# A change to a kernel

A Trainium2 kernel in raw Bass. Each change is traced through the code before it is run; then its result is given, and at the end why.

## The inputs

From the reference program:

~~~python
kernel_name = 'mk_seq_preln_d1_jaxref_r8_92be91'
_drawn_inputs = setup_inputs
def setup_inputs(seed: int=0):
    np.random.seed(seed)
    _w = jnp.asarray
    def _L0_attn_setup():
        import jax, jax.numpy as jnp
        import numpy as np
        B, L, D = (2, 256, 256)
        H, HK = (32, 8)
        HD = D // H
        W = 128
        key = jax.random.key(seed)
        ks = jax.random.split(key, 5)
        s = 1.0 / np.sqrt(D).astype(np.float32)
        return {'x': jax.random.normal(ks[0], (B, L, D), jnp.float32), 'wq': jax.random.normal(ks[1], (D, D), jnp.float32) * s, 'wk': jax.random.normal(ks[2], (D, HK * HD), jnp.float32) * s, 'wv': jax.random.normal(ks[3], (D, HK * HD), jnp.float32) * s, 'wo': jax.random.normal(ks[4], (D, D), jnp.float32) * s}
    _L0_attn_in = _L0_attn_setup()
    def _L0_ffn_setup():
        import jax, jax.numpy as jnp
        import numpy as np
        E, TOPK, H, I, NSH = (8, 2, 256, 640, 2)
        B, S = (2, 128)
        key = jax.random.key(seed)
        ks = jax.random.split(key, 8)
        sc = 0.02
        return {'x': jax.random.normal(ks[0], (B, S, H), dtype=jnp.float32), 'w_router': jax.random.normal(ks[1], (E, H), dtype=jnp.float32), 'wg': jax.random.normal(ks[2], (E, I, H), dtype=jnp.float32) * sc, 'wu': jax.random.normal(ks[3], (E, I, H), dtype=jnp.float32) * sc, 'wd': jax.random.normal(ks[4], (E, H, I), dtype=jnp.float32) * sc, 'sg': jax.random.normal(ks[5], (NSH, I, H), dtype=jnp.float32) * sc, 'su': jax.random.normal(ks[6], (NSH, I, H), dtype=jnp.float32) * sc, 'sd': jax.random.normal(ks[7], (NSH, H, I), dtype=jnp.float32) * sc}
    _L0_ffn_in = _L0_ffn_setup()
    _d = {'L0_attn_x': _L0_attn_in['x'], 'L0_attn_wq': _L0_attn_in['wq'], 'L0_attn_wk': _L0_attn_in['wk'], 'L0_attn_wv': _L0_attn_in['wv'], 'L0_attn_wo': _L0_attn_in['wo'], 'L0_ffn_w_router': _L0_ffn_in['w_router'], 'L0_ffn_wg': _L0_ffn_in['wg'], 'L0_ffn_wu': _L0_ffn_in['wu'], 'L0_ffn_wd': _L0_ffn_in['wd'], 'L0_ffn_sg': _L0_ffn_in['sg'], 'L0_ffn_su': _L0_ffn_in['su'], 'L0_ffn_sd': _L0_ffn_in['sd']}
    _x0 = _d['L0_attn_x']
    _d['L0_attn_x'] = jax.random.normal(jax.random.fold_in(jax.random.key(seed), 1), (2, 1024, 256), dtype=_x0.dtype)
    del _x0
    return _d
def setup_inputs(seed=0):
    import zlib
    import numpy as np
    out = dict(_drawn_inputs(seed))
    spreads = {}
    factors = {'L0_ffn_w_router': 3.41, 'L0_ffn_wg': 2.991, 'L0_ffn_wu': 2.963, 'L0_ffn_wd': 2.961}
    for name, (base, spread) in spreads.items():
        noise = np.random.default_rng([zlib.crc32(name.encode()), seed]).standard_normal(out[name].shape)
        drawn = base * np.exp(spread * noise) if base else spread * noise
        out[name] = jnp.asarray(drawn.astype(out[name].dtype))
    for name, factor in factors.items():
        out[name] = (out[name] * factor).astype(out[name].dtype)
    return out
~~~

## The kernel

This version passes the check below. Parts that the changes do not touch are left out, as marked.

~~~python
from contextlib import ExitStack
import numpy as np
import concourse.bass as bass
from concourse import mybir
P = 128
B, L, D = 2, 1024, 256
T = B * L
NT = T // P
H, KV, HD = 32, 8, 8
REP = H // KV
BAND = 128
E, TOPK, I, NSH = 8, 2, 640, 2
KD = D // P
KI = I // P
NC = 4
CT = T // NC
TPC = CT // P
NG = B * KV
# ... lines 19 to 24 left out
PARTS = 3
ROWS = PARTS * PARTS * HD
# ... lines 27 to 31 left out
AX = mybir.AxisListType.X
# ... lines 33 to 36 left out
ds = bass.ds
QC, KT = L // 512, L // P
# ... lines 39 to 43 left out
FIRST = 1
RING = 24
LAG = 3
def unit_of(c):
    return c // REP
def last_group(u):
    return (u * REP + REP - 1) // GROUP
def masked_tiles(u):
    qc, kt = divmod(u, KT)
    return [(qt - qc * TPC, qt == kt) for qt in (kt, kt + 1) if qc * TPC <= qt < (qc + 1) * TPC]
# ... lines 54 to 62 left out
def build(nc, x, wq, wk, wv, wo, wr, wexp, wsh, out):
    q_scr = nc.dram_tensor("q_scr", [PARTS, NG, HD, REP * L], BF16).ap()
    k_scr = nc.dram_tensor("k_scr", [PARTS, NG * HD, L], BF16).ap()
    shift_scr = nc.dram_tensor("shift_scr", [NG, SHIFT_ROWS, REP * KT, P], BF16).ap()
    o_scr = nc.dram_tensor("o_scr", [QC, NG, REP, 2 * HD, CT], F32).ap()
    xn_scr = nc.dram_tensor("xn_scr", [T + P, D], F32).ap()
    ctx = ExitStack()
    with ctx:
        def sb(name, shape, dt=F32):
            return ctx.enter_context(nc.sbuf_tensor(name, shape, dt))[tuple(slice(None) for _ in shape)]
        def sem(name):
            return ctx.enter_context(nc.semaphore(name))
        xres = sb("xres", [P, NT, D])
        x2T = sb("x2T", [P, KD, T])
        ident = sb("ident", [P, P])
        stats = sb("stats", [P, TPC, 6])
        meanvar = sb("meanvar", [P, TPC, 2])
        rstd = sb("rstd", [P, TPC])
        wo_sb = sb("wo_sb", [P, KD, D])
        wr_sb = sb("wr_sb", [P, KD, E])
# ... lines 83 to 103 left out
        before = sb("before", [P, P], BF16)
        onesb = sb("onesb", [P, P], BF16)
        WEXP = KD * 2 * I + KI * D
        arena = sb("arena", [P, E * WEXP])
        top = [0]
        def carve(n):
            a = arena[:, top[0]:top[0] + n]
            top[0] += n
            assert top[0] <= E * WEXP, top[0]
            return a
        wshare = sb("wshare", [P, NSH, WEXP])
        prob = carve(RING * 512).rearrange("p (c q) -> p c q", c=RING)
        ring_end = top[0]
        top[0] = 0
        xn1 = carve(2 * TPC * D).rearrange("p (s t d) -> p s t d", s=2, d=D)
        x1T = carve(2 * KD * CT).rearrange("p (s k t) -> p s k t", s=2, k=KD)
# ... lines 120 to 125 stand in the diff
        numer = carve(KD * CT).rearrange("p (k t) -> p k t", k=KD)
        denom = carve(KD * CT).rearrange("p (k t) -> p k t", k=KD)
        xnc = carve(TPC * D).rearrange("p (t d) -> p t d", d=D)
        xTc = carve(KD * CT).rearrange("p (k t) -> p k t", k=KD)
        hsh = carve(HR * CT).rearrange("p (s t) -> p s t", s=HR)
        gsh = carve(2 * CT).rearrange("p (s t) -> p s t", s=2)
        last_hsh = x2T[:, 0, 0:HR * CT].rearrange("p (s t) -> p s t", s=HR)
        last_gsh = xres[:, 0:TPC, :].rearrange("p t d -> p (t d)").rearrange("p (s t) -> p s t", s=2)
        pos_hot = xres[:, TPC:3 * TPC, :].rearrange("p t d -> p (t d)").rearrange("p (t q) -> p t q", t=NT)
        tile_hot = x2T[:, 1, 0:2 * NT * NTILE].rearrange("p (t v j) -> p t v j", t=NT, v=2)
        top[0] = ring_end
        wq_sb = carve(KD * D).rearrange("p (k n) -> p k n", k=KD)
        wk_sb = carve(KD * KV * HD).rearrange("p (k n) -> p k n", k=KD)
        wv_sb = carve(KD * KV * HD).rearrange("p (k n) -> p k n", k=KD)
        vaug = carve(NG * KT * 32).rearrange("p (g t c) -> p g t c", g=NG, t=KT)
        vst = carve(2 * KT * 32).rearrange("p (s t c) -> p s t c", s=2, t=KT)
        qst = carve(2 * REP * L // 2).bitcast(BF16).rearrange("p (s h q) -> p s h q", s=2, h=REP)
        kst = carve(2 * L // 2).bitcast(BF16).rearrange("p (s k) -> p s k", s=2)
        assert top[0] <= FAR * WEXP
        top[0] = FAR * WEXP
        bandmask = carve((2 * KT - 1) * P)
        maxjunk = carve(2 * L).rearrange("p (s k) -> p s k", s=2)
        assert top[0] >= FAR * WEXP + 2 * KD * CT
        rowmax = carve(REP * KT)
        headsum = carve(2 * 32 // 2).bitcast(BF16).rearrange("p (w c) -> p w c", w=2)
        squares = carve(2 * 3 * CT // 2).bitcast(BF16).rearrange("p (s m t) -> p s m t", s=2, m=3)
        norms = carve(NC)
        norm = carve(1)
        norm_row = carve(6)
        flag = carve(1).bitcast(I32)
        shift_by = carve(1)
        ones_row = carve(P)
        shift = carve(SHIFT_ROWS * P // 2).bitcast(BF16).rearrange("p (a q) -> p a q", a=SHIFT_ROWS)
        zero = carve(D)
        top[0] = E * WEXP - QC * 512
        osb = carve(QC * 512).rearrange("p (s q) -> p s q", s=QC)
        wall = arena[:, :].rearrange("p (e n) -> p e n", e=E)
        top_w = [0]
        def carve_w(*shape):
            n = int(np.prod(shape))
            a = wshare[:, :, :].rearrange("p j n -> p (j n)")[:, top_w[0]:top_w[0] + n]
            top_w[0] += n
            assert top_w[0] <= NSH * WEXP
            return a
        xsb = carve_w(2, D).rearrange("p (s d) -> p s d", s=2)
        xsT = carve_w(2, KD, P).rearrange("p (s k t) -> p s k t", s=2, k=KD)
# ... lines 172 to 175 left out
        ps = ctx.enter_context(nc.psum_tensor("ps", [P, 8, 512], F32))[:, :, :]
        w_in, const = sem("w_in"), sem("const")
        dve_step, pool_step = sem("dve_step"), sem("pool_step")
        a_xn, a_tp, a_xT, a_proj, a_v, a_vsb = (sem(n) for n in ("a_xn", "a_tp", "a_xT", "a_proj", "a_v", "a_vsb"))
        a_p0, a_rem, a_p1, a_p2 = (sem(n) for n in ("a_p0", "a_rem", "a_p1", "a_p2"))
        qk_stored = [sem("qk_stored0"), sem("qk_stored1")]
        shift_stored = sem("shift_stored")
        m_in, m_scores, m_free, m_t, m_shift = (sem(n) for n in ("m_in", "m_scores", "m_free", "m_t", "m_shift"))
        m_step = sem("m_step")
        st_in = [sem("st_in0"), sem("st_in1")]
        s_ready, s_free, masked, p_free, acc_free = (sem(n) for n in ("s_ready", "s_free", "masked", "p_free", "acc_free"))
        v_staged = sem("v_staged")
        o_stored = [sem("o_stored0"), sem("o_stored1")]
        c_in, c_oT, c_proj, c_xn, c_kept, c_tp = (sem(n) for n in ("c_in", "c_oT", "c_proj", "c_xn", "c_kept", "c_tp"))
        c_xT, c_xTc, c_lg, c_lsb = (sem(n) for n in ("c_xT", "c_xTc", "c_lg", "c_lsb"))
        r_exp, r_sel, r_rank, r_hot, r_table, r_tiles, r_index = (sem(n) for n in (
            "r_exp", "r_sel", "r_rank", "r_hot", "r_table", "r_tiles", "r_index"))
        wsh_in, wexp_lo, wexp_hi = sem("wsh_in"), sem("wexp_lo"), sem("wexp_hi")
        s_gu, s_act, s_hid, s_down, s_out = (sem(n) for n in ("s_gu", "s_act", "s_hid", "s_down", "s_out"))
        e_in = [sem("e_in0"), sem("e_in1")]
        e_tx, e_xT, e_gu, e_act, e_hid, e_th, e_hT, e_mm, e_y = (sem(n) for n in (
            "e_tx", "e_xT", "e_gu", "e_act", "e_hid", "e_th", "e_hT", "e_mm", "e_y"))
        row_out = [sem(f"row_out{c}") for c in range(NC)]
# ... lines 199 to 210 stand in the diff
        C_DVE = 1 + TPC + 2 * TPC + 1 + TPC - 1
        QK_STORE = 16 * 3
        STACK_IN = 16 * 2 * PARTS
        PAIR_IN = STACK_IN + 16
        block = ctx.enter_context(nc.Block())
        def wait_apart(eng, what, value):
            eng.wait_ge(what, value)
            eng.sem_inc(apart, 1)
        def layernorm(eng, src, dst, base, n0, xn_done, round_):
            n = n0
            for t in range(TPC):
                nc.vector.bn_stats(stats[:, t, :], src(t)).then_inc(dve_step, 1)
                n += 1
            for t in range(TPC):
                wait_apart(eng, dve_step, base + n0 + t + 1)
                nc.vector.bn_aggr(meanvar[:, t, :], stats[:, t, :]).then_inc(dve_step, 1)
                n += 1
            eng.wait_ge(dve_step, base + n)
            nc.vector.tensor_scalar(rstd[:, :], meanvar[:, :, 1], EPS, None, ALU.add).then_inc(ln_var, 1)
            eng.wait_ge(ln_sd, round_)
            nc.vector.reciprocal(rstd[:, :], rstd[:, :]).then_inc(dve_step, 1)
            n += 1
            eng.wait_ge(dve_step, base + n)
            for t in range(TPC):
                last = nc.vector.tensor_scalar(dst(t), src(t), meanvar[:, t, 0:1], rstd[:, t:t + 1],
                                               ALU.subtract, ALU.mult)
                if t < TPC - 1:
                    last.then_inc(dve_step, 1)
                    n += 1
            last.then_inc(xn_done, 1)
            return n
        @block.sync
        def _(sp):
# ... lines 244 to 256 stand in the diff
                             .rearrange("(p x) q -> p (x q)", p=P),
                             zero.bitcast(BF16)[:, 0:512]).then_inc(shift_stored, 16)
# ... lines 259 to 297 stand in the diff
                    sp.dma_start(o_scr[qc, ds(n, 1), h, :, :].rearrange("o r t -> (o r) t"),
                                 osb[32 * h:32 * h + 2 * HD, qc, :]).then_inc(o_stored[qc], 16)
            def pair_io(it, last):
                for s in range(2):
                    n = it * 2 + s
                    store_acc(n, 0)
                    if not last:
# ... lines 305 to 312 stand in the diff
                b, qc = divmod(c, QC)
                for k in range(KD):
                    for part, dst in ((0, numer), (1, denom)):
                        n0 = b * KV + k * (KV // 2)
                        sp.dma_start(dst[:, k, :], o_scr[qc, n0:n0 + KV // 2, :, part * HD:(part + 1) * HD, :]
                                     .rearrange("n h d t -> (n h) d t")).then_inc(c_in, 16)
            sp.wait_ge(o_stored[0], 16 * REP * KV + FIRST)
            load_sums(0)
            pair_io(NG // 2 - 1, True)
            for c in range(1, NC):
                b, qc = divmod(c, QC)
                sp.wait_ge(o_stored[qc], 16 * REP * KV * (b + 1) + FIRST)
# ... lines 325 to 327 left out
            for qc in range(QC):
                sp.wait_ge(o_stored[qc], 16 * REP * NG + FIRST)
            for e in range(FAR):
                sp.dma_start(wall[:, e, :], wexp[e]).then_inc(wexp_lo, 16)
            def store_rows(c):
                sp.wait_ge(s_out, c * TPC + TPC + FIRST)
                sp.dma_start(out[c * CT:(c + 1) * CT, :].rearrange("(t p) d -> p t d", p=P),
                             xres[:, c * TPC:(c + 1) * TPC, :]).then_inc(row_out[c], 16)
            for c in range(NC - 1):
                store_rows(c)
            sp.wait_ge(c_lsb, NC + FIRST)
            sp.wait_ge(c_kept, 16 * NC + FIRST)
            for e in range(FAR, E):
                sp.dma_start(wall[:, e, :], wexp[e]).then_inc(wexp_hi, 16)
            store_rows(NC - 1)
            sp.wait_ge(e_added, 16 * NTILE)
        @block.gpsimd
        def _(pool):
            n = [0]
            def step(ins):
                n[0] += 1
                ins.then_inc(pool_step, 1)
# ... lines 350 to 356 stand in the diff
                step(nc.gpsimd.affine_select(out=headsum[:, w, :], in_=headsum[:, w, :], compare_op=ALU.is_ge, fill=0.0,
                                             base=0, pattern=[[-rows, 32]], channel_multiplier=1))
                nc.gpsimd.affine_select(out=headsum[:, w, :], in_=headsum[:, w, :], compare_op=ALU.is_ge, fill=0.0,
                                        base=rows - 1, pattern=[[rows, 32]], channel_multiplier=-1) \
                    .then_inc(first_const, 1)
            step(nc.gpsimd.memset(vaug[:, :, :, :], 0.0))
            nc.gpsimd.memset(vaug[:, :, :, HD:2 * HD], 1.0).then_inc(first_const, 1)
            nc.gpsimd.memset(qst[:, :, :, :].bitcast(F32), 0.0).then_inc(const, 1)
            nc.gpsimd.memset(kst[:, :, :], 1.0).then_inc(const, 1)
            nc.gpsimd.memset(ones_row[:, :], 1.0).then_inc(const, 1)
            step(nc.gpsimd.memset(before[:, :], 1.0))
            nc.gpsimd.affine_select(out=before[:, :], in_=before[:, :], compare_op=ALU.is_gt, fill=0.0, base=0,
                                    pattern=[[1, P]], channel_multiplier=-1).then_inc(const, 1)
            nc.gpsimd.memset(onesb[:, :], 1.0).then_inc(const, 1)
            nc.gpsimd.iota(steps[:, :], [[1, NTILE]], base=0, channel_multiplier=0,
                           allow_small_or_imprecise_dtypes=True).then_inc(const, 1)
            nc.gpsimd.iota(row_no[:, :], [[0, NTILE]], base=0, channel_multiplier=1,
                           allow_small_or_imprecise_dtypes=True).then_inc(const, 1)
            nc.gpsimd.iota(column[:, :], [[1, P]], base=0, channel_multiplier=0,
                           allow_small_or_imprecise_dtypes=True).then_inc(const, 1)
            nc.gpsimd.iota(token_less_T[:, :], [[P, NT]], base=-T, channel_multiplier=1,
                           allow_small_or_imprecise_dtypes=True).then_inc(const, 1)
            nc.gpsimd.iota(tile_starts[:, :], [[P, NTILE + 1]], base=0, channel_multiplier=0,
                           allow_small_or_imprecise_dtypes=True).then_inc(const, 1)
            nc.gpsimd.iota(prio[:, :, :], [[0, NT], [-1, E]], base=E, channel_multiplier=0,
                           allow_small_or_imprecise_dtypes=True).then_inc(const, 1)
            wide = (2 * KT - 1) * P
            step(nc.gpsimd.memset(bandmask[:, :], MASKED))
            step(nc.gpsimd.affine_select(out=bandmask[:, :], in_=bandmask[:, :], compare_op=ALU.is_gt, fill=0.0,
                                         base=(KT - 1) * P, pattern=[[-1, wide]], channel_multiplier=1))
            nc.gpsimd.affine_select(out=bandmask[:, :], in_=bandmask[:, :], compare_op=ALU.is_ge, fill=0.0,
                                    base=BAND - (KT - 1) * P, pattern=[[1, wide]], channel_multiplier=-1) \
                .then_inc(band_ready, 1)
            with pool.Fori(0, NG) as n_:
                for u in range(UNITS):
                    for qt, own in masked_tiles(u):
                        wait_apart(pool, s_free, n_ * NGR + (2 + last_group(u) + 1))
                        c0 = u * REP % RING
                        ap = prob[:, c0:c0 + REP, qt * P:(qt + 1) * P]
                        last = nc.gpsimd.affine_select(
                            out=ap, in_=ap, compare_op=ALU.is_ge if own else ALU.is_gt, fill=0.0, base=0,
                            pattern=[[0, REP], [-1 if own else 1, P]], channel_multiplier=1 if own else -1)
                        last.then_inc(masked, 1)
            def stage(dst, src, n):
                nc.gpsimd.tensor_copy(dst, src).then_inc(now_ix, 1)
                wait_apart(pool, now_ix, n)
            def gather(j, p, n):
                stage(now_from[:, p:p + 1], slot_from[:, ds(j, 1)], n)
# ... lines 405 to 407 left out
            def add(j, p, n):
                pool.wait_ge(e_y, j + 1 + FIRST)
                stage(now_to[:, p:p + 1], slot_to[:, ds(j, 1)], n)
# ... lines 411 to 415 left out
            pool.wait_ge(c_kept, 16 * NC + FIRST)
            pool.wait_ge(padded, 32)
            pool.wait_ge(r_index, 2)
            pool.wait_ge(s_down, NC)
# ... lines 420 to 424 left out
            for c in range(NC):
                pool.wait_ge(row_out[c], 16)
            with pool.Fori(0, NTILE // 2 - 2) as i:
# ... lines 428 to 430 left out
                    gather(j + 4, p, i * 4 + (p * 2 + 5))
                    add(j, p, i * 4 + (p * 2 + 6))
            for j in range(NTILE - 4, NTILE):
                add(j, j % 2, NTILE + j + 1)
        @block.scalar
        def _(act):
            act.sem_inc(s_free, 2)
# ... lines 438 to 459 stand in the diff
            act.sem_inc(p_free, UNITS)
            with act.Fori(0, NG) as n:
                for k, (c, m) in enumerate(GROUPS):
                    back, u = freed_by(k)
                    act.wait_ge(p_free, n * UNITS + (UNITS * (1 - back) + u + 1))
                    act.wait_ge(s_ready, n * NGR + (k + 1))
                    nc.scalar.activation(
                        prob[:, c % RING:c % RING + m, :], ps[:, 3 * (k % 2):3 * (k % 2) + m, :], ACT.Exp,
                        bias=shift_by[:, 0:1], scale=SCALE).then_inc(s_free, 1)
            def x2_out(c):
                act.wait_ge(c_tp, c + 1)
                for k in range(KD):
                    nc.scalar.copy(x2T[:, k, ds(c * CT, CT)], ps[:, 6 + k, :]).then_inc(c_xT, 1)
                act.dma_start(xn_scr[ds(c * CT, CT), :].rearrange("(t p) d -> p t d", p=P), xnc).then_inc(c_kept, 16)
            STEPS = NSH * KI
            def shared(c, more):
                for q in range(STEPS):
# ... lines 477 to 480 left out
                    if more and q == 1:
                        root(c + (NC + 2))
                    if more and q == 4:
                        x2_out(c + 1)
            root(NC + 1)
            x2_out(0)
            with act.Fori(0, NC - 1) as c:
                shared(c, True)
            act.wait_ge(c_lsb, NC + FIRST)
            nc.scalar.activation(rt[:, 0, :, :], logits[:, :, :], ACT.Exp, scale=-1.0).then_inc(r_exp, 1)
            act.wait_ge(row_out[0], 16)
            shared(NC - 1, False)
            def xT_out(j, p):
                act.wait_ge(e_tx, j + 1)
                nc.scalar.copy(xsT[:, p, :, :], ps[:, 7, 0:D].rearrange("p (k t) -> p k t", k=KD)).then_inc(e_xT, 1)
# ... lines 496 to 500 left out
            with act.Fori(0, NTILE // 2 - 1) as i:
# ... lines 502 to 504 left out
                    xT_out(j + 1, 1 - p)
            gate(NTILE - 2, 0)
            xT_out(NTILE - 1, 1)
            gate(NTILE - 1, 1)
        @block.vector
        def _(dve):
            dve.sem_inc(m_free, 2)
            dve.sem_inc(a_p1, 3)
# ... lines 513 to 542 stand in the diff
            nc.vector.reduce_max(norm[0:96, :], norms[0:96, :], AX).then_inc(u_norm, 1)
            dve.wait_ge(u_row, 1)
            nc.vector.reduce_max(norm_row[0:1, 0:1], ps[0:1, 7, 0:64], AX)
            nc.vector.reduce_max(norm_row[0:1, 1:2], ps[0:1, 7, 64:96], AX).then_inc(u_step, 1)
            dve.wait_ge(u_step, 1)
            nc.vector.tensor_tensor(norm_row[0:1, 2:3], norm_row[0:1, 0:1], norm_row[0:1, 1:2], ALU.mult) \
                .then_inc(u_step, 1)
            dve.wait_ge(u_step, 2)
# ... lines 551 to 560 left out
            base = NC * A_DVE
            dve.wait_ge(u_flag, 2)
            with dve.If(dve.value_load(flag[0:1, 0:1], min_val=0, max_val=1) > 0):
                dve.wait_ge(band_ready, 1)
                with dve.Fori(0, NG) as g:
                    for q in range(REP * KT):
                        wait_apart(dve, m_scores, g * (REP * KT) + (q + 1) + FIRST)
                        w0 = (KT - 1 - q % KT) * P
                        nc.vector.tensor_tensor_reduce(
                            out=maxjunk[:, q % 2, :], in0=ps[:, 2 * (q % 2):2 * (q % 2) + 2, :].rearrange("p b n -> p (b n)"),
                            in1=bandmask[:, w0:w0 + L], scale=1.0, scalar=-3.0e38, op0=ALU.add, op1=ALU.max,
# ... lines 572 to 574 left out
                    nc.vector.tensor_scalar(shift[0:REP * KT, 0, :], ps[0:REP * KT, 7, 0:P], -1.0, None, ALU.mult) \
                        .then_inc(m_step, 1)
                    dve.wait_ge(m_step, g + 1)
                    nc.vector.scalar_tensor_tensor(out=shift[0:REP * KT, 1, :], in0=ps[0:REP * KT, 7, 0:P], scalar=-1.0,
                                                   in1=shift[0:REP * KT, 0, :], op0=ALU.mult, op1=ALU.subtract) \
                        .then_inc(m_shift, 1)
            def stage_values(g, s):
                nc.vector.tensor_copy(vst[:, s, :, :], vaug[:, ds(g, 1), :, :].rearrange("p o t c -> p (o t) c")) \
                    .then_inc(v_staged, 1)
            def pair_out(g, s, more):
                for qc in range(QC):
                    dve.wait_ge(p_free, g * UNITS + (UNITS + (qc + 1) * KT))
                    dve.wait_ge(o_stored[qc], g * (16 * REP) + FIRST)
# ... lines 588 to 592 left out
            with dve.Fori(0, NG // 2 - 1) as it:
                for s in range(2):
                    pair_out(it * 2 + s, s, True)
            def x_rows(c, t):
                return xres[:, ds(c * TPC + t, 1), :].rearrange("p o d -> p (o d)")
# ... lines 598 to 603 left out
            def new_rows(c):
                n = 1
                for t in range(TPC):
# ... lines 607 to 612 left out
                n = layernorm(dve, lambda t: x_rows(c, t), lambda t: xnc[:, t, :], c * C_DVE + first_base, n, c_xn,
                              c + (NC + 1))
                assert n == C_DVE, (n, C_DVE)
            def xT_copy(c):
                dve.wait_ge(c_tp, c + 1)
                dve.wait_ge(c_xT, c * KD + KD)
# ... lines 619 to 666 left out
            m1, m2, top, wsum, w1, w2, slot0, slot1 = (per_t[:, i] for i in range(8))
# ... lines 668 to 687 left out
            def place():
# ... lines 689 to 697 left out
                link(nc.vector.tensor_tensor(pre, scan[a], total, ALU.subtract))
                ntile, end0, end1, start = (per_e[:, i] for i in range(4))
                link(nc.vector.tensor_tensor(cmp[:, 0:NT, :].rearrange("p k e -> p e k"),
                                             scan[a][:, NT - 1].unsqueeze(2).to_broadcast([P, E, NT]),
                                             tile_starts[:, 0:NT].unsqueeze(1).to_broadcast([P, E, NT]), ALU.is_gt))
                link(nc.vector.reduce_sum(ntile, cmp[:, 0:NT, :].rearrange("p k e -> p e k"), AX))
# ... lines 704 to 710 left out
                link(nc.vector.tensor_tensor(start, ends[a], ntile, ALU.subtract))
                link(nc.vector.tensor_scalar(start, start, float(P), None, ALU.mult))
                link(nc.vector.tensor_tensor(pre, pre, start.unsqueeze(1).to_broadcast([P, NT, E]), ALU.add))
                link(nc.vector.tensor_tensor(pre, pre, rank, ALU.add))
                for slot, one in ((slot0, first), (slot1, second)):
                    link(nc.vector.tensor_tensor(eq, pre, one, ALU.mult))
                    link(nc.vector.reduce_sum(slot, eq, AX))
                link(nc.vector.tensor_tensor(cmp[:, :, :], ends[a].unsqueeze(1).to_broadcast([P, NTILE, E]),
                                             steps[:, :].unsqueeze(2).to_broadcast([P, NTILE, E]), ALU.is_le))
                link(nc.vector.reduce_sum(tile_ef[:, :], cmp[:, :, :], AX))
                link(nc.vector.tensor_scalar(tile_ef[:, :], tile_ef[:, :], float(E - 1), None, ALU.min))
                nc.vector.tensor_copy(tile_e[:, :], tile_ef[:, :]).then_inc(r_tiles, 1)
            def slot_rows(k):
                slot, w, tiles = (slot0, slot1)[k], (w1, w2)[k], wsum
                over_tiles = lambda v, n: v.unsqueeze(2).to_broadcast([P, NT, n])
# ... lines 726 to 730 left out
                link(nc.vector.tensor_tensor(from_tile[:, :, :], over_tiles(slot, NTILE + 1),
                                             tile_starts[:, :].unsqueeze(1).to_broadcast([P, NT, NTILE + 1]), ALU.is_ge))
                link(nc.vector.reduce_sum(tiles, from_tile[:, :, 1:], AX))
                link(nc.vector.scalar_tensor_tensor(out=slot, in0=tiles, scalar=-float(P), in1=slot, op0=ALU.mult, op1=ALU.add))
                link(nc.vector.tensor_tensor(tile_hot[:, :, 1, :], from_tile[:, :, 0:NTILE], from_tile[:, :, 1:],
                                             ALU.subtract))
                nc.vector.tensor_tensor(pos_hot, column[:, :].unsqueeze(1).to_broadcast([P, NT, P]),
                                        slot.unsqueeze(2).to_broadcast([P, NT, P]), ALU.is_equal).then_inc(r_hot, 1)
# ... lines 739 to 750 left out
            shared(NC - 1, False, select, place, slot_rows, slot_table)
# ... lines 752 to 760 left out
            def y_out(j, p):
                dve.wait_ge(e_mm, j + 1)
                wait_apart(dve, y_free, j + 1)
                nc.vector.tensor_scalar(ysb[:, p, :], ps[:, 6, 0:D], slot_w[:, ds(j, 1)], None, ALU.mult).then_inc(e_y, 1)
            up(0, 0)
            with dve.Fori(0, NTILE // 2 - 1) as i:
                for p in range(2):
                    j = i * 2 + p
                    hT_out(j, p)
                    up(j + 1, 1 - p)
                    y_out(j, p)
            hT_out(NTILE - 2, 0)
            up(NTILE - 1, 1)
            y_out(NTILE - 2, 0)
            hT_out(NTILE - 1, 1)
# ... lines 776 to 813 stand in the diff
            pe.wait_ge(const, N_CONST)
            nc.tensor.matmul(ps[:, 7, 128:129], ones_row[0:1, :], norm_row[0:1, 5:6], start=True, stop=True) \
                .then_inc(u_shift, 1)
            pe.wait_ge(u_bias, 1)
            pe.wait_ge(a_p2, NC * 3)
            with pe.If(pe.value_load(flag[0:1, 0:1], min_val=0, max_val=1) > 0):
                with pe.Fori(0, NG) as n:
                    pe.wait_ge(m_in, n * STACK_IN + STACK_IN)
                    for h in range(REP):
                        for qt in range(KT):
# ... lines 824 to 831 stand in the diff
                    nc.tensor.transpose(ps[0:REP * KT, 7, 0:P], rowmax[:, :], ident[:, :]).then_inc(m_t, 1)
                pe.wait_ge(m_shift, NG + FIRST)
            def scores(n, s, half, k):
                if k == 0:
                    pe.wait_ge(st_in[s], half * PAIR_IN + PAIR_IN)
                pe.wait_ge(s_free, n * NGR + (k + 1))
                c0, m = GROUPS[k]
                for c in range(c0, c0 + m):
                    u, h = divmod(c, REP)
                    qc, kt = divmod(u, KT)
                    last = nc.tensor.matmul(ps[:, 3 * (k % 2) + c - c0, :], kst[:, s, kt * P:(kt + 1) * P],
                                            qst[:, s, h, qc * 512:(qc + 1) * 512], start=True, stop=True)
                last.then_inc(s_ready, 1)
            def values(n, s, u):
                qc, kt = divmod(u, KT)
# ... lines 847 to 851 left out
                if kt == 0:
                    pe.wait_ge(acc_free, n * QC + (qc + 1))
                for h in range(REP):
                    last = nc.tensor.matmul(ps[32 * h:32 * h + 32, 6 + qc, :], vst[:, s, kt, :],
                                            prob[:, (u * REP + h) % RING, :], start=(kt == 0), stop=(kt == KT - 1))
                last.then_inc(p_free, 1)
            def pair(n, half, s, last):
                u = 0
                for k in range(NGR):
                    ahead = k + LAG
                    if ahead < NGR:
                        scores(n, s, half, ahead)
                    elif not last:
                        scores(n + 1, 1 - s, half + s, ahead - NGR)
# ... lines 866 to 870 left out
            with pe.Fori(0, NG // 2 - 1) as it:
# ... lines 872 to 875 left out
            pe.wait_ge(acc_free, 2 + NG * QC)
            def project(c):
                pe.wait_ge(c_oT, c + 1)
                pe.wait_ge(c_lsb, c + FIRST)
                for t in range(TPC):
                    for k in range(KD):
                        last = nc.tensor.matmul(ps[:, 6 + t // 2, t % 2 * D:(t % 2 + 1) * D],
                                                numer[:, k, t * P:(t + 1) * P], wo_sb[:, k, :],
                                                start=(k == 0), stop=(k == KD - 1))
                    if t % 2:
                        last.then_inc(c_proj, 1)
            def transpose_rows(c):
                pe.wait_ge(c_xn, c + 1)
                for k in range(KD):
                    for t in range(TPC):
                        last = nc.tensor.transpose(ps[:, 6 + k, t * P:(t + 1) * P], xnc[:, t, k * P:(k + 1) * P],
                                                   ident[:, :])
                last.then_inc(c_tp, 1)
            def router(c):
                pe.wait_ge(c_xTc, c + 1)
                for t in range(TPC):
                    for k in range(KD):
                        last = nc.tensor.matmul(ps[:, 6, t * E:(t + 1) * E], xTc[:, k, t * P:(t + 1) * P],
                                                wr_sb[:, k, :], start=(k == 0), stop=(k == KD - 1))
# ... lines 900 to 920 left out
            def shared_down(c, q, more):
                if q == 0:
                    pe.wait_ge(s_out, c * TPC + FIRST)
# ... lines 924 to 952 left out
            pe.wait_ge(wsh_in, 16 * NSH)
# ... lines 954 to 956 left out
            pe.wait_ge(s_out, NC * TPC + FIRST)
# ... lines 958 to 962 left out
            def routed_xT(j, p, half):
                pe.wait_ge(e_in[p], half * 16 + 16)
# ... lines 965 to 1043 left out
~~~

## The check

Each version is built for the chip and then run in the instruction-level simulator with its race detector on. The run must end, and the outputs must be finite and agree with the reference within bounds. A version can fail by a data race, a semaphore race, a deadlock, NaN or inf, wrong values, a read of memory that it has not written, or a refusal by the build. The simulator fills memory that was never written with NaN and refuses most reads of bytes that still belong to an earlier tile.

## Change 1, to the kernel above

~~~diff
--- before.py
+++ after.py
@@ -120,6 +120,9 @@
         rem = carve(2 * 3 * CT).rearrange("p (s m t) -> p s m t", s=2, m=3)
         parts = carve(2 * 3 * PARTS * CT // 2).bitcast(BF16).rearrange("p (s m a t) -> p s m a t", s=2, m=3, a=PARTS)
         assert top[0] <= ring_end
+        top[0] = 0
+        gqst = carve(REP * L // 2).bitcast(BF16).rearrange("p (h q) -> p h q", h=REP)
+        gkst = carve(L // 2).bitcast(BF16)
         FAR = 6
         HR = 3
         top[0] = FAR * WEXP
@@ -199,12 +202,13 @@
         e_added, y_free, now_ix, padded = sem("e_added"), sem("y_free"), sem("now_ix"), sem("padded")
         apart = sem("apart")
         ln_var, ln_sd = sem("ln_var"), sem("ln_sd")
-        first_const, zero_ready, x_half = sem("first_const"), sem("zero_ready"), [sem("x_half0"), sem("x_half1")]
+        first_const, zero_ready, ident_ready = sem("first_const"), sem("zero_ready"), sem("ident_ready")
+        x_in = [sem(f"x_in{c}") for c in range(NC)]
         a_sq, a_norm, u_norm, u_top, u_root, u_row, u_bias, u_flag = (sem(n) for n in (
             "a_sq", "a_norm", "u_norm", "u_top", "u_root", "u_row", "u_bias", "u_flag"))
         u_shift, u_step, a_normax = sem("u_shift"), sem("u_step"), sem("a_normax")
         band_ready = sem("band_ready")
-        N_FIRST = 5
+        N_FIRST = 4
         N_CONST = 11
         A_LN = 2 * TPC + 1 + TPC - 1
         A_DVE = A_LN
@@ -244,13 +248,9 @@
             for one in (*qk_stored, m_scores, shift_stored, *o_stored, c_proj, c_kept, m_shift, s_hid, s_out, e_xT,
                         e_hid, e_hT, e_y, a_vsb, a_normax, c_lsb):
                 sp.sem_inc(one, FIRST)
-            for b in range(B):
-                sp.dma_start(xres[:, b * KT:(b + 1) * KT, :],
-                             x[b * L:(b + 1) * L, :].rearrange("(t p) d -> p t d", p=P)).then_inc(x_half[b], 16)
-            for dst, w in ((wq_sb, wq), (wk_sb, wk), (wv_sb, wv), (wo_sb, wo), (wr_sb, wr)):
-                sp.dma_start(dst, w.rearrange("(k p) n -> p k n", p=P)).then_inc(w_in, 16)
-            for j in range(NSH):
-                sp.dma_start(wshare[:, j, :], wsh[j]).then_inc(wsh_in, 16)
+            for c in range(NC):
+                sp.dma_start(xres[:, c * TPC:(c + 1) * TPC, :],
+                             x[c * CT:(c + 1) * CT, :].rearrange("(t p) d -> p t d", p=P)).then_inc(x_in[c], 16)
             sp.wait_ge(zero_ready, 1)
             for n in range(2):
                 sp.dma_start(shift_scr[n * 8:(n + 1) * 8].rearrange("n a r q -> (n a r) q")
@@ -259,39 +259,47 @@
             for rows in (xn_scr, out):
                 sp.dma_start(rows[T:T + P, :], zero).then_inc(padded, 16)
             q_rows = q_scr.rearrange("a n d (h l) -> a (n d h) l", l=L)
-            with sp.Fori(0, B) as b:
-                for qc in range(QC):
-                    for m in range(3):
-                        sp.wait_ge(a_p2, (b * QC + qc) * 3 + m + 1)
-                        rows = (q_rows[:, ds(b * (H * HD) + m * P, P), qc * CT:(qc + 1) * CT] if m < 2 else
-                                k_scr[:, ds(b * (KV * HD), KV * HD), qc * CT:(qc + 1) * CT])
-                        r = P if m < 2 else KV * HD
-                        sp.dma_start(rows.rearrange("a r t -> r a t"), parts[0:r, qc, m, :, :]).then_inc(qk_stored[qc], 16)
+            def load_stack(n, q_dst, k_dst, sems):
+                for r in range(PARTS):
+                    sp.dma_start(q_dst[r * 24:(r + 1) * 24, :, :],
+                                 q_scr[:, ds(n, 1)].rearrange("a o d x -> (o a) d x")).then_inc(sems, 16)
+                    sp.dma_start(k_dst[r * 24:(r + 1) * 24, :],
+                                 k_scr[r, ds(n * HD, HD), :].unsqueeze(0).to_broadcast([PARTS, HD, L])) \
+                        .then_inc(sems, 16)
+            for c in range(NC):
+                b, qc = divmod(c, QC)
+                for m in range(3):
+                    sp.wait_ge(a_p2, c * 3 + m + 1)
+                    r0, r = (b * (H * HD) + m * P, P) if m < 2 else (b * (KV * HD), KV * HD)
+                    rows = (q_rows if m < 2 else k_scr)[:, r0:r0 + r, qc * CT:(qc + 1) * CT]
+                    sp.dma_start(rows.rearrange("a r t -> r a t"), parts[0:r, qc, m, :, :]).then_inc(qk_stored[qc], 16)
+                if c == QC:
+                    for n in range(QC):
+                        sp.wait_ge(qk_stored[n], QK_STORE + FIRST)
+                    sp.wait_ge(const, N_CONST)
+                    for n in range(2):
+                        load_stack(n, qst[:, n], kst[:, n], st_in[n])
+            for j in range(NSH):
+                sp.dma_start(wshare[:, j, :], wsh[j]).then_inc(wsh_in, 16)
             for qc in range(QC):
                 sp.wait_ge(qk_stored[qc], B * QK_STORE + FIRST)
             sp.wait_ge(shift_stored, 32 + FIRST)
-            sp.wait_ge(const, N_CONST)
-            def load_stack(n, s, sems):
-                for r in range(PARTS):
-                    sp.dma_start(qst[r * 24:(r + 1) * 24, s, :, :],
-                                 q_scr[:, ds(n, 1)].rearrange("a o d x -> (o a) d x")).then_inc(sems, 16)
-                    sp.dma_start(kst[r * 24:(r + 1) * 24, s, :],
-                                 k_scr[r, ds(n * HD, HD), :].unsqueeze(0).to_broadcast([PARTS, HD, L])) \
-                        .then_inc(sems, 16)
             sp.wait_ge(u_flag, 1)
             with sp.If(sp.value_load(flag[0:1, 0:1], min_val=0, max_val=1) > 0):
                 with sp.Fori(0, NG) as n:
                     sp.wait_ge(m_scores, n * (REP * KT) + FIRST)
-                    load_stack(n, 0, m_in)
+                    load_stack(n, gqst, gkst, m_in)
                     sp.wait_ge(m_shift, n + 1 + FIRST)
                     sp.dma_start(shift_scr[ds(n, 1)].rearrange("o a r q -> r (o a) q"), shift[0:REP * KT, :, :]) \
                         .then_inc(shift_stored, 16)
                 sp.wait_ge(shift_stored, 32 + 16 * NG + FIRST)
                 sp.wait_ge(m_scores, NG * REP * KT + FIRST)
-            def load_pair(n, s):
-                load_stack(n, s, st_in[s])
+            def load_shift(n, s):
                 sp.dma_start(qst[ROWS:ROWS + SHIFT_ROWS, s, :, :],
                              shift_scr[ds(n, 1)].rearrange("o a (h t) q -> (o a) h (t q)", h=REP)).then_inc(st_in[s], 16)
+            def load_pair(n, s):
+                load_stack(n, qst[:, s], kst[:, s], st_in[s])
+                load_shift(n, s)
             def store_acc(n, qc):
                 sp.wait_ge(acc_free, n * QC + (2 + qc + 1))
                 for h in range(REP):
@@ -305,8 +313,8 @@
                         sp.wait_ge(s_ready, n * NGR + NGR)
                         load_pair(n + 2, s)
                     store_acc(n, 1)
-            load_pair(0, 0)
-            load_pair(1, 1)
+            load_shift(0, 0)
+            load_shift(1, 1)
             with sp.Fori(0, NG // 2 - 1) as it:
                 pair_io(it, False)
             def load_sums(c):
@@ -350,7 +358,7 @@
                 pool.wait_ge(pool_step, n[0])
             step(nc.gpsimd.memset(ident[:, :], 0.0))
             nc.gpsimd.affine_select(out=ident[:, :], in_=ident[:, :], compare_op=ALU.not_equal, fill=1.0, base=0,
-                                    pattern=[[-1, P]], channel_multiplier=1).then_inc(first_const, 1)
+                                    pattern=[[-1, P]], channel_multiplier=1).then_inc(ident_ready, 1)
             nc.gpsimd.memset(zero[:, :], 0.0).then_inc(zero_ready, 1)
             step(nc.gpsimd.memset(headsum[:, :, :], 1.0))
             for w, rows in enumerate((REP * HD, HD)):
@@ -438,22 +446,32 @@
             def root(n):
                 act.wait_ge(ln_var, n)
                 nc.scalar.activation(rstd[:, :], rstd[:, :], ACT.Sqrt).then_inc(ln_sd, 1)
-            with act.Fori(0, B) as b:
-                for qc in range(QC):
-                    root(b * QC + (qc + 1))
-                for qc in range(QC):
-                    c = b * QC + qc
-                    act.wait_ge(a_tp, c + 1)
-                    for k in range(KD):
-                        nc.scalar.copy(x1T[:, qc, k, :], ps[:, k, :]).then_inc(a_xT, 1)
-                    act.wait_ge(qk_stored[qc], b * QK_STORE + FIRST)
-                    for m in range(3):
-                        r = P if m < 2 else KV * HD
-                        act.wait_ge(a_proj, c * 3 + m + 1)
-                        nc.scalar.copy(parts[0:r, qc, m, 0, :], ps[0:r, 2 + m, :])
-                        nc.scalar.activation(squares[0:r, qc, m, :], ps[0:r, 2 + m, :], ACT.Square).then_inc(a_p0, 1)
-                        act.wait_ge(a_rem, c * 3 + m + 1)
-                        nc.scalar.copy(parts[0:r, qc, m, 1, :], rem[0:r, qc, m, :]).then_inc(a_p1, 1)
+            def xT1_out(c):
+                act.wait_ge(a_tp, c + 1)
+                for k in range(KD):
+                    nc.scalar.copy(x1T[:, c % 2, k, :], ps[:, k, :]).then_inc(a_xT, 1)
+            def first_parts(c):
+                qc = c % QC
+                act.wait_ge(qk_stored[qc], c // QC * QK_STORE + FIRST)
+                for m in range(3):
+                    r = P if m < 2 else KV * HD
+                    act.wait_ge(a_proj, c * 3 + m + 1)
+                    nc.scalar.copy(parts[0:r, qc, m, 0, :], ps[0:r, 2 + m, :]).then_inc(a_p0, 1)
+                    act.wait_ge(a_p0, c * 3 + m + 1)
+                    nc.scalar.activation(squares[0:r, qc, m, :], parts[0:r, qc, m, 0, :], ACT.Square).then_inc(a_sq, 1)
+                    act.wait_ge(a_rem, c * 3 + m + 1)
+                    nc.scalar.copy(parts[0:r, qc, m, 1, :], rem[0:r, qc, m, :]).then_inc(a_p1, 1)
+            for dst, w in ((wq_sb, wq), (wk_sb, wk), (wv_sb, wv), (wo_sb, wo), (wr_sb, wr)):
+                act.dma_start(dst, w.rearrange("(k p) n -> p k n", p=P)).then_inc(w_in, 16)
+            root(1)
+            root(2)
+            xT1_out(0)
+            for c in range(NC):
+                first_parts(c)
+                if c + 1 < NC:
+                    xT1_out(c + 1)
+                if c + 2 < NC:
+                    root(c + 3)
             act.wait_ge(u_top, 1)
             nc.scalar.activation(norm_row[0:1, 3:4], norm_row[0:1, 2:3], ACT.Sqrt).then_inc(u_root, 1)
             act.wait_ge(u_bias, 1)
@@ -513,30 +531,32 @@
             dve.sem_inc(acc_free, 2)
             dve.sem_inc(y_free, 2)
             nc.vector.memset(squares[KV * HD:P, :, 2, :], 0.0).then_inc(first_const, 1)
-            dve.wait_ge(x_half[0], 16)
-            dve.wait_ge(x_half[1], 16)
+            def norm1(c):
+                dve.wait_ge(x_in[c], 16)
+                layernorm(dve, lambda t: xres[:, c * TPC + t, :], lambda t: xn1[:, c % 2, t, :], c * A_LN, 0, a_xn, c + 1)
+            def last_parts(c):
+                b, qc = divmod(c, QC)
+                for m in range(3):
+                    r = P if m < 2 else KV * HD
+                    dve.wait_ge(a_p0, c * 3 + m + 1)
+                    nc.vector.tensor_tensor(rem[0:r, qc, m, :], ps[0:r, 2 + m, :], parts[0:r, qc, m, 0, :],
+                                            ALU.subtract).then_inc(a_rem, 1)
+                    dve.wait_ge(a_p1, c * 3 + (m + 1 + 3))
+                    nc.vector.tensor_tensor(parts[0:r, qc, m, 2, :], rem[0:r, qc, m, :], parts[0:r, qc, m, 1, :],
+                                            ALU.subtract).then_inc(a_p2, 1)
+                dve.wait_ge(a_v, c + 1)
+                nc.vector.tensor_copy(vaug[:, b * KV:(b + 1) * KV, qc * TPC:(qc + 1) * TPC, 0:HD],
+                                      ps[:, 5, 0:TPC * KV * HD].rearrange("p (t g d) -> p g t d", t=TPC, g=KV)) \
+                    .then_inc(a_vsb, 1)
+                dve.wait_ge(a_norm, c + 1)
+                nc.vector.reduce_max(norms[0:96, c:c + 1], ps[0:96, 6, :], AX).then_inc(a_normax, 1)
+            norm1(0)
+            norm1(1)
             dve.wait_ge(first_const, N_FIRST)
-            with dve.Fori(0, B) as b:
-                for qc in range(QC):
-                    c = b * QC + qc
-                    layernorm(dve, lambda t: xres[:, ds(c * TPC + t, 1), :].rearrange("p o d -> p (o d)"),
-                              lambda t: xn1[:, qc, t, :], b * (QC * A_LN), qc * A_LN, a_xn, c + 1)
-                for qc in range(QC):
-                    c = b * QC + qc
-                    dve.wait_ge(a_v, c + 1)
-                    nc.vector.tensor_copy(vaug[:, ds(b * KV, KV), qc * TPC:(qc + 1) * TPC, 0:HD],
-                                          ps[:, 5, 0:TPC * KV * HD].rearrange("p (t g d) -> p g t d", t=TPC, g=KV)) \
-                        .then_inc(a_vsb, 1)
-                    for m in range(3):
-                        r = P if m < 2 else KV * HD
-                        dve.wait_ge(a_p0, c * 3 + m + 1)
-                        nc.vector.tensor_tensor(rem[0:r, qc, m, :], ps[0:r, 2 + m, :], parts[0:r, qc, m, 0, :],
-                                                ALU.subtract).then_inc(a_rem, 1)
-                        dve.wait_ge(a_p1, c * 3 + (m + 1 + 3))
-                        nc.vector.tensor_tensor(parts[0:r, qc, m, 2, :], rem[0:r, qc, m, :], parts[0:r, qc, m, 1, :],
-                                                ALU.subtract).then_inc(a_p2, 1)
-                    dve.wait_ge(a_norm, c + 1)
-                    nc.vector.reduce_max(norms[0:96, ds(c, 1)], ps[0:96, 6, :], AX).then_inc(a_normax, 1)
+            for c in range(NC):
+                last_parts(c)
+                if c + 2 < NC:
+                    norm1(c + 2)
             dve.wait_ge(a_p2, NC * 3)
             dve.wait_ge(a_normax, NC + FIRST)
             dve.wait_ge(const, N_CONST)
@@ -776,38 +796,41 @@
             y_out(NTILE - 1, 1)
         @block.tensor
         def _(pe):
+            def transpose_x(c):
+                pe.wait_ge(a_xn, c + 1)
+                for k in range(KD):
+                    for t in range(TPC):
+                        last = nc.tensor.transpose(ps[:, k, t * P:(t + 1) * P], xn1[:, c % 2, t, k * P:(k + 1) * P],
+                                                   ident[:, :])
+                last.then_inc(a_tp, 1)
+            pe.wait_ge(ident_ready, 1)
+            transpose_x(0)
             pe.wait_ge(first_const, N_FIRST)
             pe.wait_ge(w_in, 16 * 5)
-            with pe.Fori(0, B) as b:
-                for qc in range(QC):
-                    c = b * QC + qc
-                    pe.wait_ge(a_xn, c + 1)
+            for c in range(NC):
+                pe.wait_ge(a_xT, c * KD + KD)
+                for m in range(3):
+                    w = wq_sb[:, :, m * P:(m + 1) * P] if m < 2 else wk_sb
+                    r = P if m < 2 else KV * HD
+                    pe.wait_ge(a_p1, c * 3 + (m + 1))
                     for k in range(KD):
-                        for t in range(TPC):
-                            last = nc.tensor.transpose(ps[:, k, t * P:(t + 1) * P], xn1[:, qc, t, k * P:(k + 1) * P],
-                                                       ident[:, :])
-                    last.then_inc(a_tp, 1)
-                    pe.wait_ge(a_xT, c * KD + KD)
-                    for m in range(3):
-                        w = wq_sb[:, :, m * P:(m + 1) * P] if m < 2 else wk_sb
-                        r = P if m < 2 else KV * HD
-                        pe.wait_ge(a_p1, c * 3 + (m + 1))
-                        for k in range(KD):
-                            last = nc.tensor.matmul(ps[0:r, 2 + m, :], w[:, k, :], x1T[:, qc, k, :],
-                                                    start=(k == 0), stop=(k == KD - 1))
-                        last.then_inc(a_proj, 1)
-                    pe.wait_ge(a_vsb, c + FIRST)
-                    for t in range(TPC):
-                        for k in range(KD):
-                            last = nc.tensor.matmul(ps[:, 5, t * 64:(t + 1) * 64], x1T[:, qc, k, t * P:(t + 1) * P],
-                                                    wv_sb[:, k, :], start=(k == 0), stop=(k == KD - 1))
-                    last.then_inc(a_v, 1)
-                    pe.wait_ge(a_normax, c + FIRST)
-                    for m in range(3):
-                        pe.wait_ge(a_p0, c * 3 + m + 1)
-                        last = nc.tensor.matmul(ps[32 * m:32 * m + 32, 6, :], headsum[:, m // 2, :],
-                                                squares[:, qc, m, :], start=True, stop=True)
-                    last.then_inc(a_norm, 1)
+                        last = nc.tensor.matmul(ps[0:r, 2 + m, :], w[:, k, :], x1T[:, c % 2, k, :],
+                                                start=(k == 0), stop=(k == KD - 1))
+                    last.then_inc(a_proj, 1)
+                pe.wait_ge(a_vsb, c + FIRST)
+                for t in range(TPC):
+                    for k in range(KD):
+                        last = nc.tensor.matmul(ps[:, 5, t * 64:(t + 1) * 64], x1T[:, c % 2, k, t * P:(t + 1) * P],
+                                                wv_sb[:, k, :], start=(k == 0), stop=(k == KD - 1))
+                last.then_inc(a_v, 1)
+                if c + 1 < NC:
+                    transpose_x(c + 1)
+                pe.wait_ge(a_normax, c + FIRST)
+                pe.wait_ge(a_sq, c * 3 + 3)
+                for m in range(3):
+                    last = nc.tensor.matmul(ps[32 * m:32 * m + 32, 6, :], headsum[:, m // 2, :],
+                                            squares[:, c % QC, m, :], start=True, stop=True)
+                last.then_inc(a_norm, 1)
             pe.wait_ge(u_norm, 1)
             nc.tensor.transpose(ps[0:1, 7, 0:96], norm[0:96, :], ident[0:96, 0:96]).then_inc(u_row, 1)
             pe.wait_ge(u_flag, 2)
@@ -824,8 +847,8 @@
                             q = h * KT + qt
                             pe.wait_ge(m_free, n * (REP * KT) + (q + 1))
                             for half in range(2):
-                                last = nc.tensor.matmul(ps[:, 2 * (q % 2) + half, :], qst[0:ROWS, 0, h, qt * P:(qt + 1) * P],
-                                                        kst[0:ROWS, 0, half * 512:(half + 1) * 512], start=True, stop=True)
+                                last = nc.tensor.matmul(ps[:, 2 * (q % 2) + half, :], gqst[0:ROWS, h, qt * P:(qt + 1) * P],
+                                                        gkst[0:ROWS, half * 512:(half + 1) * 512], start=True, stop=True)
                             last.then_inc(m_scores, 1)
                     pe.wait_ge(m_free, n * (REP * KT) + (REP * KT + 2))
                     pe.wait_ge(m_shift, n + FIRST)
~~~

### Trace

1. The hunks, in order.
 - New views `gqst`, `gkst` at arena offset 0.
 - Semaphores `ident_ready` and four `x_in` replace two `x_half`; `N_FIRST` goes from 5 to 4.
 - SP: x loads per chunk; weight loads leave SP; `wshare` loads move later; the chunk loop is unrolled; `load_stack` for pairs 0 and 1 is hoisted to c == 2.
 - The guard loads `gqst`/`gkst`; `load_shift` is split off.
 - Pool: ident increments `ident_ready`.
 - ACT: issues weight DMAs; `Square` reads `parts` and increments `a_sq`; `a_p0` moves to the copy.
 - DVE: `norm1`/`last_parts` interleaved, new order.
 - PE: `transpose_x(c + 1)` runs ahead of the norm matmul; the guard matmuls read the new views.

2. Views. `gqst` takes REP*L//2 = 2048 words, exactly xn1 (2*4*256 = 2048). `gkst` takes 512, words 2048..2559, which is x1T slot 0, k = 0. Both lie inside the prob ring (24*512 = 12288). Can a guard load hit live xn1 or x1T? SP loads them after `sp.wait_ge(u_flag, 1)`. Printed lines put a DVE wait of `a_normax` NC + FIRST before `u_norm`, PE's transpose after that, and the flag chain after `u_row` (part of the chain is left out). `a_normax` = 5 needs PE's norm(3), which follows V(3) and every transpose. Can ACT's exp write prob while the guard reads? Exp waits for `s_ready`, incremented by PE after the guard matmuls; the Trainium skill's TensorE page says matmuls complete in program order. In the guard, load n waits for `m_scores` at n*32+1, so matmuls of n-1 are done. `top[0]` is reset to FAR*WEXP next, so later carves keep their places.

3. Constants. `first_const` increments: two headsum selects, the vaug ones, the DVE squares memset: 4 = `N_FIRST`. PE waits for `ident_ready` 1 before its first transpose, and for 4 before any headsum use. DVE waits for 4 before its vaug copy. `const`: qst, kst, ones_row, before, onesb and six iotas make 11.

4. Hoisted loads. After the three stores of c = 2, SP waits for `qk_stored[n]` ≥ 49. Could chunk 2's increments on `qk_stored[0]` stand in for chunk 0's? ACT's `first_parts(2)` waits for `qk_stored[0]` ≥ 1*48+1 before any parts of chunk 2; only then can a_p0, a_p2 and SP's chunk 2 stores follow. Those 49 exist before chunk 2's DMAs are issued. `qk_stored[1]` at that point has only chunk 1's 48 and the 1. So neither wait is ambiguous.

5. Does the hoisted read touch bytes still being written? q_scr pairs 0 and 1 are rows 0..63 of each part; chunks 2 and 3 write b = 1, rows 256 on. k_scr rows 0..15 are read, rows 64..127 written. Columns 0..511 and 512..1023 come from chunks 0 and 1, both stored. SBUF targets qst/kst start beyond ring_end and the weights; `const` 11 covers their memsets. `st_in[n]` gets 6*16 here and 16 from `load_shift`: 112 = `PAIR_IN`, which PE's k == 0 wait needs in full. Shift rows are loaded after `shift_stored` 33, and after the guard's stores when it is taken. The next `load_pair(n + 2, s)` waits for `s_ready`, and both qk_stored totals were met earlier.

6. Layernorm counts. A_LN = 2*4+1+3 = 12 `dve_step` per chunk; bases 0, 12, 24, 36, and `NC * A_DVE` = 48 after. `root` runs 1, 2, then 3 after c = 0, 4 after c = 1; `round_` is c + 1. `x_in[c]` gets one DMA each. All match.

7. Slot reuse. `norm1(2)` writes xn1 slot 0 after `last_parts(0)` saw `a_v` 1, behind transpose 0. `norm1(3)` after `a_v` 2. ACT's `xT1_out(2)` overwrites x1T slot 0 after `a_tp` 3; transpose 2 follows V(1), hence V(0). PE writes banks 0 and 1 for chunk c+1 after `a_xT` c*2+2, so ACT has read them.

8. Banks 2 to 4. ACT copies, then increments a_p0; DVE then reads the same bank. Does `Square` meet DVE in the bank? It now reads `parts`, so no; it waits for its own a_p0 first, closing the read-after-write. PE's chunk 1, m = 0 waits for a_p1 ≥ 4: initial 3 plus ACT's second copy, itself behind a_rem 1, so ACT and DVE are finished. Banks 5 and 6 are gated by `a_vsb` and `a_normax` at c + 1.

9. Squares and rem. The norm matmul waits for `a_sq` 3c+3, all three squares; a_p0 would no longer suffice and is not used. Chunk 2 overwrites slot 0 after `a_proj` 7, behind PE's norm(0). rem slot 0 for chunk 2 follows a_p1 of chunk 0, so ACT has read it. DVE's second subtract waits for a_p1 3c+m+4, past its own rem write. Rows 64..127 of m = 2 hold the memset zeros. Squaring bf16 values moves the norm by a bf16 rounding; it feeds only a softmax shift and the guard choice, and squares were bf16 already. The threshold lines are left out.

10. Deadlock. c = 0: PE proj, V(0), transpose 1 (`norm1(1)` already done), norm(0). ACT `first_parts(0)` needs PE's a_proj and DVE's a_rem; `xT1_out(1)` needs transpose 1; root(3) follows. DVE `last_parts(0)` needs norm(0), then `norm1(2)` takes root(3). c = 1: transpose 2 needs `norm1(2)`, which waits for nothing of c = 1; norm(1), `xT1_out(2)`, root(4), `norm1(3)`. c = 2: transpose 3 needs `norm1(3)`, reachable. c = 3: no further transpose or `norm1`. SP's wait for const depends only on Pool, whose setup has no outside waits. No cycle.

11. Moved DMAs. Five weight loads from ACT reach `w_in` 80, which PE awaits before projecting; the skill's DMA page allows plain loads from ACT. `wshare` loads end in `wsh_in` 32, awaited by PE before the shared work. Its routed scratch is printed only in part, and was already loaded ahead of that phase. Views `gqst[0:ROWS, h, ...]` are bf16 against bf16, 72 rows, all written by three 24-row loads, with `m_in` 96 each.

12. Weighing: no step ends in a fault. The riskiest new access is the early read of q_scr/k_scr at c == 2, closed by the wait of 49 on both `qk_stored` and by ACT's same wait ahead of chunk 2's stores. What remains is the omitted guard threshold and scratch lines. The forecast is a pass.

Verdict before the run: it passes the check (chance of passing: 86 in 100).

### Result

The version passed the check.

## Why change 1 passed

A near version failed with a data race:

~~~text
PsumBankConflict: PSUM bank conflict (core 0): DVE READ(ps) and the earlier Activation READ(ps) both use PSUM bank 2, partitions 0-31, and nothing orders them: the earlier instruction is Activation instruction #11 and engine DVE is only synchronized with Activation instructions through #10.
Prior Instruction I-711 : ACT Activation out=[dt.bfloat16@arena_set+54144:[[61440, 128], [1, 512]]] in=[dt.float32@ps_set+1024:[[4096, 128], [1, 512]], 0, 1, 0] func=ActivationFunctionType.Square  update:S[a_sq]++1
[cut]
~~~

From that version to this one:

~~~diff
--- before.py
+++ after.py
@@ -458,5 +458,6 @@
                     act.wait_ge(a_proj, c * 3 + m + 1)
                     nc.scalar.copy(parts[0:r, qc, m, 0, :], ps[0:r, 2 + m, :]).then_inc(a_p0, 1)
-                    nc.scalar.activation(squares[0:r, qc, m, :], ps[0:r, 2 + m, :], ACT.Square).then_inc(a_sq, 1)
+                    act.wait_ge(a_p0, c * 3 + m + 1)
+                    nc.scalar.activation(squares[0:r, qc, m, :], parts[0:r, qc, m, 0, :], ACT.Square).then_inc(a_sq, 1)
                     act.wait_ge(a_rem, c * 3 + m + 1)
                     nc.scalar.copy(parts[0:r, qc, m, 1, :], rem[0:r, qc, m, :]).then_inc(a_p1, 1)
~~~

The place most easily broken is PSUM bank `2 + m`, where ACT and DVE both read the projection. Before the change, `Square` read `ps[0:r, 2 + m, :]` and carried the `a_p0` increment, so DVE's `dve.wait_ge(a_p0, c * 3 + m + 1)` covered both ACT reads. The change moves `a_p0` to the copy, so DVE may start its `rem` subtraction while `Square` runs. It is safe because `Square` now takes `parts[0:r, qc, m, 0, :]` from SBUF, and `act.wait_ge(a_p0, c * 3 + m + 1)` orders that read behind the copy that wrote it.

The near version kept `Square` on `ps` after the early `a_p0`. Its message names this pair: Activation instruction #11, `Square` with `update:S[a_sq]++1`, against a DVE read of bank 2, with DVE synchronized only through #10. The DVE line is likely the `rem` subtraction.

The deciding rule stands in the message and in the Trainium skill's PSUM page: two engines on one bank and quadrant need an order, even when both only read. PE's later write is held by `a_p1`, behind `a_rem`. The hoisted stack load is held by `sp.wait_ge(qk_stored[n], QK_STORE + FIRST)` together with ACT's wait for 49 ahead of chunk 2's stores. The pass covers the simulator; the chip was not run.

The trace in hindsight. The forecast was right. Step 8 decided it: it asked whether `Square` meets DVE in the bank and closed it with the `parts` operand and the extra `a_p0` wait. Recounted: 49 is 48 + 1, 112 is 96 + 16, 12 layernorm increments per chunk give 48 after four, and `gqst` takes 2048 words. Step 12 ranked the early scratch read as riskiest, while the near run shows the bank read was the close one. Step 2 in part (the flag chain), step 9 on the guard threshold and step 11 on the routed scratch rested on left-out lines; the pass shows no failure there for the tested inputs. Whether the guard branch was taken is not shown.

To carry over. When a semaphore increment moves from the last to an earlier of two same-engine reads of a PSUM bank, check what the remaining instruction still reads there and which other engine the increment releases, reads against reads included.
